# A change to a kernel

A Trainium2 kernel in raw Bass. Each change is traced through the code before it is run; then its result is given, and at the end why.

## The inputs

From the reference program:

~~~python
kernel_name = 'mk_xattn_seq_d2_seqx_r8_8b004c'
~~~

The reference program's inputs, by name, type and shape:

~~~text
x: float32 [4, 256, 160]
ctx_2048: float32 [4, 1601, 256]
fside_Bx4x4_0: float32 [4, 4, 4]
fside_S_0: float32 [256]
L0_xattn_w_q: float32 [160, 160]
L0_xattn_w_k: float32 [256, 160]
L0_xattn_w_v: float32 [256, 160]
L0_xattn_w_k_ip: float32 [256, 160]
L0_xattn_w_v_ip: float32 [256, 160]
L0_xattn_w_out: float32 [160, 160]
L0_xattn_b_out: float32 [160]
L1_xattn_W_q: float32 [160, 160]
L1_xattn_W_k: float32 [256, 160]
L1_xattn_W_v: float32 [256, 160]
L1_xattn_W_k_ip: float32 [256, 160]
L1_xattn_W_v_ip: float32 [256, 160]
L1_xattn_W_out: float32 [160, 160]
L1_xattn_b_out: float32 [160]
~~~

## The kernel

This version passes the check below. Parts that the changes do not touch are left out, as marked.

~~~python
from contextlib import ExitStack
import numpy as np
import concourse.bass as bass
from concourse import mybir
F32 = mybir.dt.float32
BF16 = mybir.dt.bfloat16
F16 = mybir.dt.float16
U32 = mybir.dt.uint32
ALU = mybir.AluOpType
ACT = mybir.ActivationFunctionType
AX = mybir.AxisListType
P = 128
B, S, D, C = 4, 256, 160, 256
H, DH = 20, 8
TOK = 1601
IP = (8, 4)
TXT = (TOK - IP[0], TOK - IP[1])
NT = (TOK + P - 1) // P
NPAD = NT * P
NK = 1600
PAIRS = H // 2
G = B * PAIRS
NH = S // P
U = B * NH
# ... lines 25 to 38 left out
def build(nc, x, ctx_in, bbox, spatial, w, consts, out):
    top = ExitStack()
    with top:
        def sbuf(name, shape, dt, stack=top):
            return stack.enter_context(nc.sbuf_tensor(name, shape, dt))
        KS = [nc.dram_tensor(f"k_parts_{l}", [H, B, 3, DH, NK], BF16).ap() for l in range(2)]
        QS = [nc.dram_tensor(f"q_parts_{l}", [H, 6, DH, B, S], BF16).ap() for l in range(2)]
        VS = [nc.dram_tensor("v_cols_0", [PAIRS, B, P, NT, 2 * VW[0]], F32).ap(),
              nc.dram_tensor("v_cols_1", [PAIRS, B, P, 2 * NT * 2 * VW[1]], F16).ap()]
        ps_x = top.enter_context(nc.psum_tensor("ps_x", [P, 2, 512], F32))
        ps_y = top.enter_context(nc.psum_tensor("ps_y", [P, 2, 512], F32))
        ps_t = top.enter_context(nc.psum_tensor("ps_t", [P, 2, 512], F32))
        ps_v = top.enter_context(nc.psum_tensor("ps_v", [P, 512], F32))
        ps_n = top.enter_context(nc.psum_tensor("ps_n", [P, 512], F32))
        banks = [ps_x[:, 0], ps_x[:, 1], ps_y[:, 0], ps_y[:, 1], ps_t[:, 0], ps_t[:, 1], ps_v[:, :], ps_n[:, :]]
        K = dict(
            ident=sbuf("ident", [P, P], F32), identb=sbuf("identb", [P, P], BF16), fold=sbuf("fold", [P, 2 * VW[0]], F32),
            xq=sbuf("xq", [P, U, D], F32),
            ipT=sbuf("ipT", [P, 2, B, IP[0]], F32),
            eh=sbuf("eh", [P, B, NT, XW], F16), el=sbuf("el", [P, B, NT, XW], F16),
            inv=sbuf("inv", [P, 3, B], F32),
            res=sbuf("res", [P, G * NH * 2 * VW[1]], F32),
            n2=sbuf("n2", [P, G, 4], F32),
            kb=sbuf("kb", [P, RING, NPAD], BF16),
            qb=sbuf("qb", [P, RING, 2 * S], BF16),
        )
        for layer in range(2):
            with ExitStack() as st:
                n = IP[layer]
                L = dict(
                    parts=(sbuf(f"qp0_{layer}", [P, 3, U * P], BF16, st), sbuf(f"qp1_{layer}", [D - P, 3, U * P], BF16, st)),
                    kq_loaded=[st.enter_context(nc.semaphore(f"kq_loaded_{m}_{layer}")) for m in range(RING)],
                    sent=[st.enter_context(nc.semaphore(f"sent_{m}_{layer}")) for m in range(2)],
                    wo=(sbuf(f"wo0_{layer}", [P, D], F32, st), sbuf(f"wo1_{layer}", [D - P, D], F32, st)),
                    bv=tuple(sbuf(f"bv{i}_{layer}", [b - a, B, D], F32, st) for i, (a, b) in enumerate(token_rows(layer))),
# ... lines 74 to 79 stand in the diff
                             v1_sent=st.enter_context(nc.semaphore("v1_sent")), v_sent=st.enter_context(nc.semaphore("v_sent")))
                    with ExitStack() as first:
                        e32 = sbuf("e32", [P, NT, C], F32, first)
                        ctx_loaded = first.enter_context(nc.semaphore("ctx_loaded"))
# ... lines 84 to 92 stand in the diff
CHUNK_AT = ({0: (1, 3), 2: (1, 4), 3: (1, 5), 5: (1, 6), 7: (1, 7), 8: (2, 0), 10: (2, 1), 11: (2, 2)},
            {0: (1, 1), 2: (1, 2), 3: (1, 3), 5: (1, 4), 6: (1, 5), 8: (1, 6), 9: (1, 7), 11: (2, 0)})
PRODUCTS_AT = {1: (0, 1), 2: (2, 3), 4: (4, 5), 7: (6, 7), 9: (8, 9), 10: (10, 11), 12: (12,)}
def send_cut_v(sp, VS, L, b):
    sp.dma_start(VS[1][:, bass.ds(b, 1)].rearrange("g b p n -> p b g n"), L["vcut"][:].rearrange("p g c t i n -> p g (c t i n)")).then_inc(L["v1_sent"], 16)
def load_pair(sp, K, L, layer, KS, QS, k, o, first=False):
    n = o % RING
    loaded = L["kq_loaded"][n]
    for i in range(2):
        for j, parts in K_RUNS:
            src = KS[bass.ds(2 * (k + o // B) + i, 1), o % B, 0:parts, :, 0:TXT[layer]].rearrange("h j d k -> (h j d) k")
            r0 = 48 * i + DH * j
            sp.dma_start(K["kb"][r0:r0 + DH * parts, n, 0:TXT[layer]], src).then_inc(loaded, 16)
    if first:
        sp.wait_ge(L["sent"][0], 16 * 6)
    for i in range(2):
        src = QS[bass.ds(2 * (k + o // B) + i, 1), :, :, o % B, :].rearrange("h j d q -> (h j d) q")
        sp.dma_start(K["qb"][48 * i:48 * i + 48, n, i * S:(i + 1) * S], src).then_inc(loaded, 16)
def result_of(K, layer):
    return K["res"][:, 0:G * NH * 2 * VW[layer]].rearrange("p (g h i v) -> p g h i v", g=G, h=NH, i=2)
def prepare(nc, K, L, banks, ctx_in, w, e32, ctx_loaded, KS, QS, VS):
    with ExitStack() as st:
        def sbuf(name, shape, dt):
            return st.enter_context(nc.sbuf_tensor(name, shape, dt))
        def sem(name):
            return st.enter_context(nc.semaphore(name))
# ... lines 119 to 127 left out
        wv = sbuf("wv", [P, 2, 2 * D + IP[1]], F32)
# ... lines 129 to 134 left out
        weights_in, init = sem("weights_in"), sem("init")
        pool_init = sem("pool_init")
        filled = [sem(f"filled_{n}") for n in range(8)]
        freed = [sem(f"freed_{n}") for n in range(8)]
        ip_done, k0_done, k1_done, k2_done = sem("ip_done"), sem("k0_done"), sem("k1_done"), sem("k2_done")
        k_sent = sem("k_sent")
        amax_done, amax_all, bits = sem("amax_done"), sem("amax_all"), sem("bits")
        vh_done = sem("vh_done")
        centred, exp_done, sm_step = sem("centred_0"), sem("exp_done_p"), sem("sm_step")
        smax = K["res"][:, RR * KC:RR * KC + U * H]
        ssum = K["n2"][:].rearrange("p g h -> p (g h)")[:, 0:U * H]
        eh_done, el_done = sem("eh_done"), sem("el_done")
# ... lines 147 to 149 left out
        with nc.Block() as block:
            @block.sync
            def _(sp):
                def load(b):
                    src = ctx_in[b] if isinstance(b, int) else ctx_in[bass.ds(b, 1)].rearrange("a t c -> (a t) c")
                    sp.dma_start(e32[:, 0:NT - 1, :], src[0:P * (NT - 1)].rearrange("(t p) c -> p t c", p=P)).then_inc(ctx_loaded, 16)
                    sp.dma_start(e32[0:LAST, NT - 1, :], src[P * (NT - 1):TOK]).then_inc(ctx_loaded, 16)
                def send(b):
                    if isinstance(b, int) and b == B - 1:
                        sp.wait_ge(k_sent, 16 * SENDS * (B - 1))
                        sp.wait_ge(pool_init, 6)
                        load_pair(sp, K, L, 0, KS[0], QS[0], 0, 0, first=True)
                    for m, r0, rows, l, h0 in KSEG:
                        sp.wait_ge(k2_done, KI * b + 4 * (m + 1))
                        sp.wait_ge(init, 1)
                        for part in range(3):
                            dst = KS[l][h0:h0 + rows // DH, bass.ds(b, 1), part]
# ... lines 167 to 169 left out
                    for j in range(2):
                        for part in range(3):
                            dst = KS[1][H - KREST // DH:H, bass.ds(b, 1), part].rearrange("h b d (g j k) -> h b d g j k", j=2, k=KC)[:, :, :, :, j]
# ... lines 173 to 185 left out
                def turn(b):
# ... lines 187 to 189 left out
                    load(b)
# ... lines 191 to 197 left out
            def _(pe):
                def batch(b, first):
                    def bank(n):
                        if n >= 8 or not first:
# ... lines 202 to 229 left out
                    for t in range(NT):
                        n = TR + KI + t
                        ps = bank(n)
                        for c in range(2):
                            last = pe.matmul(ps[:, 0:2 * D + IP[1]], ctxT[:, c, t * P:(t + 1) * P], wv[:, c, :],
# ... lines 235 to 239 left out
            def copy_transposed(eng, copy, b, n):
# ... lines 241 to 244 left out
                copy(dst, src).then_inc(freed[n], 1)
# ... lines 246 to 249 left out
            def v_pieces(n, t, rows):
                dots = banks[n % 8][0:rows, 2 * D:2 * D + IP[1]].unsqueeze(1).unsqueeze(1).to_broadcast([rows, PAIRS, 2, IP[1]])
# ... lines 252 to 255 left out
            def _(act):
                def batch(b, first):
                    for n in range(TR) if first else (1, 3, 4, 5):
                        copy_transposed(act, nc.scalar.copy, b, n)
                    if first:
                        act.wait_ge(centred, 1)
                        nc.scalar.activation(L["sc"][:], L["sc"][:], ACT.Exp).then_inc(exp_done, 1)
                    if not first:
                        act.wait_ge(k_sent, 16 * SENDS * b)
                    for n in range(KI):
                        m, kc = n // 4, n % 4
                        act.wait_ge(filled[(TR + n) % 8], fills(b, TR + n))
                        nc.scalar.copy(kp[:, m, 0, kc * KC:(kc + 1) * KC], banks[(TR + n) % 8][:, 0:KC]).then_inc(k0_done, 1)
# ... lines 269 to 276 left out
                    if not first:
                        act.wait_ge(v_sent, 16 * 2 * b)
                        act.wait_ge(L["v1_sent"], 16 * b)
                    for t in range(NT):
# ... lines 281 to 283 left out
                        nc.scalar.copy(vaug[0:rows, :, t, :, 0:DH], banks[n % 8][0:rows, 0:D].rearrange("p (g i d) -> p g i d", g=PAIRS, i=2))
# ... lines 285 to 292 left out
            def _(pool):
# ... lines 294 to 296 left out
                for l, ones in ((0, vaug[:, :, :, :, DH]), (1, vcut[:, :, 0, :, :, DH])):
                    rows = TXT[l] - P * (NT - 1)
                    nc.gpsimd.memset(ones[:, :, 0:NT - 1], 1.0)
                    last = nc.gpsimd.memset(ones[0:rows, :, NT - 1], 1.0)
# ... lines 301 to 325 left out
            def _(dve):
# ... lines 327 to 335 left out
                def link(ins):
# ... lines 337 to 339 left out
                centre(nc.vector, link, L, 0, L["mask"], smax).then_inc(centred, 1)
                def batch(b, first):
                    for n in () if first else (0, 2, 6):
                        copy_transposed(dve, nc.vector.tensor_copy, b, n)
                    if not first:
                        dve.wait_ge(filled[LASTF % 8], fills(b, LASTF) - 4)
                    tok = slice(IP[0] - IP[1], IP[0])
                    ip = K["ipT"][:, :, b, tok] if isinstance(b, int) else K["ipT"][:, :, bass.ds(b, 1), tok].rearrange("p c b n -> p c (b n)")
                    nc.vector.tensor_copy(wv[:, :, 2 * D:2 * D + IP[1]], ip).then_inc(ip_done, 1)
                    nc.vector.tensor_reduce(amax[:, 0:1], e32[:], AX.XY, ALU.max, apply_absolute_value=True).then_inc(amax_done, 1)
                    for n in range(KI):
# ... lines 351 to 354 left out
                        if not first or n >= RR:
# ... lines 356 to 360 left out
                        if n == 1:
                            dve.wait_ge(amax_all, b + 2)
                            if not first:
                                dve.wait_ge(el_done, 2 * b)
                                dve.wait_ge(freed[LASTF % 8], fills(b - 1, LASTF))
                            if first:
# ... lines 367 to 375 left out
                            nc.vector.tensor_scalar(field[:, 0], total[:], -1, 386, ALU.mult, ALU.add)
                            nc.vector.tensor_scalar(field[:, 1], total[:], -132, None, ALU.add).then_inc(bits, 1)
                            dve.wait_ge(bits, 6 * b + 5)
                            inv = K["inv"][:, :, b:b + 1] if isinstance(b, int) else K["inv"][:, :, bass.ds(b, 1)]
                            nc.vector.tensor_scalar(inv.bitcast(U32), field[:, 1].unsqueeze(2), 23, None, ALU.logical_shift_left)
                            nc.vector.tensor_scalar(scales[:], field[:, 0], 23, None, ALU.logical_shift_left).then_inc(bits, 1)
                            dve.wait_ge(bits, 6 * b + 6)
                        if n in (5, 6):
                            t0, t1, rows = ((0, NT - 1, P), (NT - 1, NT, TXT[1] - P * (NT - 1)))[n - 5]
                            dve.wait_ge(eh_done, 2 * b + n - 4)
                            nc.vector.scalar_tensor_tensor(out=context_part(K["el"], rows, b, t0, t1), in0=e32[0:rows, t0:t1, :],
                                                           scalar=scales[0:rows, 0:1].bitcast(F32),
                                                           in1=context_part(K["eh"], rows, b, t0, t1), op0=ALU.mult, op1=ALU.subtract).then_inc(el_done, 1)
                    if first:
                        dve.wait_ge(exp_done, 1)
                        link(normalise(nc.vector, link, L, 0, None, ssum))
                    for t in range(NT):
                        n = TR + KI + t
                        rows = min(P, TXT[1] - t * P)
                        dve.wait_ge(vh_done, NT * b + t + 1)
                        for which, dst, src in v_pieces(n, t, rows):
                            for i in range(2):
                                last = nc.vector.scalar_tensor_tensor(out=dst[1][:, :, i], in0=src[:, :, i],
                                                                      scalar=scales[0:rows, which:which + 1].bitcast(F32),
                                                                      in1=dst[0][:, :, i], op0=ALU.mult, op1=ALU.subtract)
                        last.then_inc(freed[n % 8], 1)
# ... lines 402 to 408 stand in the diff
        def sem(name):
            return st.enter_context(nc.semaphore(f"{name}_{layer}"))
        R1 = D - P
        n = IP[layer]
        W = H * n
        CH = ((0, P), (P, D))
        RC = token_rows(layer)
        tok = slice(IP[0] - n, IP[0])
        wq = w["wq"][layer]
        xT0, xT1 = sbuf("xT0", [P, U * P], F32), sbuf("xT1", [P, U * P], F32)
        qT = (sbuf("qT0", [P, U * P], F32), sbuf("qT1", [P, U * P], F32))
        w0, w1 = sbuf("wq0", [P, D], F32), sbuf("wq1", [P, D], F32)
        parts = L["parts"]
        r = (sbuf("qr0", [P, U * P], F32), sbuf("qr1", [R1, U * P], F32))
        wki, wvi = sbuf("wki", [P, 2, D], F32), sbuf("wvi", [P, 2, D], F32)
        bias = sbuf("bias", [P, D], F32)
        mask_k = (sbuf("mask_k0", [P, W], F32), sbuf("mask_k1", [R1, W], F32))
        mask_v = tuple(sbuf(f"mask_v{i}", [b - a, D], F32) for i, (a, b) in enumerate(RC))
        ip_rep = sbuf("ip_rep", [P, 2, B, W], F32)
        kip = (sbuf("kip0", [P, B, n], F32), sbuf("kip1", [R1, B, n], F32))
        bk = (sbuf("bk0", [P, B, H, n], F32), sbuf("bk1", [P, B, H, n], F32))
        w_in, loaded, padded = sem("w_in"), sem("loaded"), sem("padded")
        turned, xT_done, made, q_done = sem("turned"), sem("xT_done"), sem("made"), sem("q_done")
        cut = (sem("cut_0"), sem("cut_1"))
        rep_done, kip_made, kip_out, bk_done = sem("rep_done"), sem("kip_made"), sem("kip_out"), sem("bk_done")
        bv_made, bv_done, sc_made = sem("bv_made"), sem("bv_done"), sem("sc_made")
        if first:
            x, ctx_in, e32, ctx_loaded, bbox = first
            tokens = sbuf("tokens", [B * IP[0], C], F32)
            boxes = sbuf("boxes", [P, B, 4, 4], F32)
            grid = sbuf("grid", [P, 1 + NH], F32)
            cond = sbuf("cond", [P, 4, B, 4], F32)
            inside = sbuf("inside", [P, B, 4], F32)
# ... lines 442 to 448 stand in the diff
                def load(dst, src, signal=loaded):
                    sp.dma_start(dst, src).then_inc(signal, 16)
                if first:
                    load(K["ident"][:], consts["ident"], first_in)
                    for h in range(2):
                        load(K["xq"][:, h * NH * 2:(h + 1) * NH * 2], x[2 * h:2 * h + 2].rearrange("b (h p) c -> p (b h) c", p=P), first_in)
                    load(w0[:], wq[0:P], w_in)
                    load(w1[0:R1], wq[P:D], w_in)
                    for b in range(B):
                        load(tokens[b * IP[0]:(b + 1) * IP[0], :], ctx_in[b, TOK - IP[0]:TOK, :], first_in)
                if not first:
                    load(w0[:], wq[0:P], w_in)
                    load(w1[0:R1], wq[P:D], w_in)
                load(wki[:], w["wk_ip"][layer].rearrange("(c p) n -> p c n", p=P))
                load(wvi[:], w["wv_ip"][layer].rearrange("(c p) n -> p c n", p=P))
                if first:
                    load(e32[:, 0:NT - 1, :], ctx_in[0, 0:P * (NT - 1)].rearrange("(t p) c -> p t c", p=P), ctx_loaded)
                    sp.wait_ge(zeroed, 1)
                    load(e32[0:TOK - P * (NT - 1), NT - 1, :], ctx_in[0, P * (NT - 1):TOK, :], ctx_loaded)
                load(mask_k[0][:], consts[f"mask_k{layer}"][0:P])
                load(mask_k[1][:], consts[f"mask_k{layer}"][P:D])
                for i, (a, b) in enumerate(RC):
                    load(mask_v[i][:], consts[f"mask_v{layer}"][a:b])
                load(L["wo"][0][:], w["wo"][layer][0:P])
                load(L["wo"][1][:], w["wo"][layer][P:D])
                load(bias[:], w["bo"][layer].partition_broadcast(P))
                if first:
# ... lines 476 to 481 stand in the diff
                    for j, part in enumerate(Q_PART):
                        dst = QS[h0:h0 + nh, j].rearrange("h d b q -> h d (b q)")
                        load(dst, parts[m][:, part, :], L["sent"][m])
                    if layer and m == 0:
                        load_pair(sp, K, L, layer, KS, QS, 0, 0, first=True)
            @block.tensor
            def _(pe):
                if first:
                    pe.wait_ge(first_in, 16 * (3 + B))
                    for c in range(2):
                        last = pe.transpose(banks[7][:, c * B * IP[0]:(c + 1) * B * IP[0]], tokens[:, c * P:(c + 1) * P],
                                            K["ident"][0:B * IP[0], 0:B * IP[0]])
                    last.then_inc(ip_turned, 1)
                for u in range(U):
                    pe.transpose(banks[u // 4][:, (u % 4) * P:(u % 4 + 1) * P], K["xq"][:, u, 0:P], K["ident"][:])
                    last = pe.transpose(banks[2 + u // 4][0:R1, (u % 4) * P:(u % 4 + 1) * P], K["xq"][:, u, P:D], K["ident"][:])
                last.then_inc(turned, 1)
                pe.wait_ge(w_in, 32)
                pe.wait_ge(padded, 2 * (P // R1 - 1))
                pe.wait_ge(xT_done, 4)
                if first:
                    pe.wait_ge(ip_out, 1)
                for m, (c0, c1) in enumerate(CH):
                    for h in range(2):
                        ps = banks[4 + 2 * m + h][0:c1 - c0, :]
# ... lines 507 to 512 stand in the diff
                                         start=(c == 0), stop=(c == 1))
                last.then_inc(kip_made, 1)
                pe.wait_ge(rep_done, 1)
                pe.wait_ge(q_done, 2)
                for b in range(B):
                    for i, (r0, r1) in enumerate(RC):
                        for c in range(2):
                            last = pe.matmul(banks[2 + b][0:r1 - r0, i * D:(i + 1) * D], ip_rep[:, c, b, r0:r1], wvi[:, c, :],
                                             start=(c == 0), stop=(c == 1))
                    last.then_inc(bv_made, 1)
                pe.wait_ge(q_done, 4)
                pe.wait_ge(bk_done, 2)
                pe.wait_ge(bv_done, B)
                pe.wait_ge(padded, 4 * (P // R1 - 1))
                for u in range(U):
                    for i in range(2):
                        last = pe.matmul(banks[u][:, 0:W], qT[i][:, u * P:(u + 1) * P], bk[i][:, u // NH].rearrange("p h n -> p (h n)"),
                                         start=(i == 0), stop=(i == 1))
                    last.then_inc(sc_made, 1)
            @block.scalar
            def _(act):
                if first:
                    act.wait_ge(ip_turned, 1)
                    nc.scalar.copy(K["ipT"][:].rearrange("p c b n -> p (c b n)"), banks[7][:, 0:2 * B * IP[0]]).then_inc(ip_out, 1)
                act.wait_ge(turned, 1)
                for h in range(2):
                    nc.scalar.copy(xT0[:, h * 512:(h + 1) * 512], banks[h]).then_inc(xT_done, 1)
                for m in range(2):
                    for h in range(2):
# ... lines 542 to 547 stand in the diff
                    act.wait_ge(sc_made, u + 1)
                    nc.scalar.activation(L["sc"][:, u], banks[u][:, 0:W], ACT.Copy, scale=SCALE)
            @block.gpsimd
            def _(pool):
                for r0 in range(R1, P, R1):
                    nc.gpsimd.memset(xT1[r0:r0 + R1, :], 0.0).then_inc(padded, 1)
                    nc.gpsimd.memset(w1[r0:r0 + R1, :], 0.0).then_inc(padded, 1)
                for r0 in range(R1, P, R1):
                    nc.gpsimd.memset(qT[1][r0:r0 + R1, :], 0.0).then_inc(padded, 1)
                    nc.gpsimd.memset(bk[1][r0:r0 + R1].rearrange("p b h n -> p (b h n)"), 0.0).then_inc(padded, 1)
                pool.wait_ge(padded, 4 * (P // R1 - 1))
                pool.wait_ge(loaded, 16 * NLOAD)
                if first:
                    pool.wait_ge(first_in, 16 * (3 + B))
                nc.gpsimd.tensor_tensor(L["base"][:], K["xq"][:], bias[:].unsqueeze(1).to_broadcast([P, U, D]), ALU.add)
            def cut_parts(eng, m, q):
                steps = cut[m]
                eng.tensor_copy(parts[m][:, 0], q).then_inc(steps, 1)
                eng.wait_ge(steps, 1)
                eng.tensor_tensor(r[m][:], q, parts[m][:, 0], ALU.subtract).then_inc(steps, 1)
                eng.wait_ge(steps, 2)
                eng.tensor_copy(parts[m][:, 1], r[m][:]).then_inc(steps, 1)
                eng.wait_ge(steps, 3)
                eng.tensor_tensor(parts[m][:, 2], r[m][:], parts[m][:, 1], ALU.subtract).then_inc(steps, 1)
            @block.vector
            def _(dve):
                vec = nc.vector
                if first:
                    vec.memset(e32[64:P, NT - 1, :], 0.0).then_inc(zeroed, 1)
                dve.wait_ge(turned, 1)
                for h in range(2):
                    vec.tensor_copy(xT1[0:R1, h * 512:(h + 1) * 512], banks[2 + h][0:R1, :]).then_inc(xT_done, 1)
                if first:
                    dve.wait_ge(ip_out, 1)
                for c in range(2):
# ... lines 583 to 588 stand in the diff
                dve.wait_ge(kip_out, 2)
                for i in range(2):
                    rows = CH[i][1] - CH[i][0]
                    vec.tensor_tensor(bk[i][0:rows], kip[i][:].unsqueeze(2).to_broadcast([rows, B, H, n]),
                                      mask_k[i][:].rearrange("p (h n) -> p h n", n=n).unsqueeze(1).to_broadcast([rows, B, H, n]),
                                      ALU.mult).then_inc(bk_done, 1)
                for b in range(B):
                    dve.wait_ge(bv_made, b + 1)
                    for i, (r0, r1) in enumerate(RC):
                        last = vec.tensor_tensor(L["bv"][i][:, b, :], banks[2 + b][0:r1 - r0, i * D:(i + 1) * D], mask_v[i][:], ALU.mult)
                    last.then_inc(bv_done, 1)
                dve.wait_ge(q_done, 4)
                cut_parts(vec, 1, qT[1][0:R1])
                if first:
                    done = [0]
                    def link(ins):
                        done[0] += 1
                        ins.then_inc(dve_step, 1)
                        dve.wait_ge(dve_step, done[0])
                    dve.wait_ge(boxes_in, 48)
                    for h in range(NH):
                        for c, (coord, at, op) in enumerate(((0, 0, ALU.is_le), (1, 1 + h, ALU.is_le), (2, 0, ALU.is_ge), (3, 1 + h, ALU.is_ge))):
                            last = vec.tensor_scalar(cond[:, c], boxes[:, :, :, coord], grid[:, at:at + 1], None, op)
                        link(last)
                        link(vec.tensor_tensor(cond[:, 0:2], cond[:, 0:2], cond[:, 2:4], ALU.mult))
                        link(vec.tensor_tensor(inside[:], cond[:, 0], cond[:, 1], ALU.mult))
                        vec.tensor_scalar(L["mask"][:, h:U:NH, 0, 4:8], inside[:], -NEG, NEG, ALU.mult, ALU.add)
                        link(vec.tensor_reduce(covered[:], inside[:], AX.X, ALU.max))
                        link(vec.tensor_scalar(L["mask"][:, h:U:NH, 0, 0:4], covered[:].unsqueeze(2).to_broadcast([P, B, 4]), NEG, None, ALU.mult))
def attend(nc, K, L, layer, KS, QS, VSs, ps_x, ps_y, ps_t, ps_v, ps_n):
    with ExitStack() as st:
        def sbuf(name, shape, dt):
            return st.enter_context(nc.sbuf_tensor(f"{name}_{layer}", shape, dt))
        def sem(name):
            return st.enter_context(nc.semaphore(f"{name}_{layer}"))
# ... lines 624 to 641 left out
        ready = sem("ready")
        kq_loaded = L["kq_loaded"]
        v_loaded = [sem(f"v_loaded_{n}") for n in range(2)]
        chunk_made, chunk_max = sem("chunk_made"), sem("chunk_max")
        m1, m2, m3, m_parts = sem("m1"), sem("m2"), sem("m3"), sem("m_parts")
        m_turned, m_rows = sem("m_turned"), sem("m_rows")
        st_made, exp_done = sem("st_made"), sem("exp_done")
        if layer:
            half_done, low_done, norm_made, norm_out = sem("half_done"), sem("low_done"), sem("norm_made"), sem("norm_out")
            v_placed = sem("v_placed")
        else:
            acc_made, acc_out, turned, turned_out = sem("acc_made"), sem("acc_out"), sem("turned"), sem("turned_out")
# ... lines 654 to 677 left out
        with nc.Block() as block:
            @block.sync
            def _(sp):
                sp.wait_ge(ready, 2)
                def load(k, o):
                    s = 4 * k + o
                    sp.wait_ge(st_made, NT * (s - RING + 1))
                    sp.wait_ge(ready, 2)
                    load_pair(sp, K, L, layer, KS, QS, k, o)
# ... lines 687 to 693 left out
                for s in range(1, RING):
                    load_pair(sp, K, L, layer, KS, QS, 0, s)
# ... lines 696 to 700 left out
                with sp.Fori(1, G // 4, 1) as k:
                    for o in range(4):
                        load_v(k, o - 3)
                        load(k, o)
# ... lines 705 to 709 left out
            def _(pe):
# ... lines 711 to 742 left out
                def turn_result(k, o):
# ... lines 744 to 748 left out
                    for h in range(NH):
# ... lines 750 to 777 left out
                def unit(k, o, q):
# ... lines 779 to 786 left out
                    b, c0 = (o - 1) % B, (1, AT)[hh // NH]
# ... lines 788 to 812 left out
            def _(act):
                def step(k, o):
                    s = 4 * k + o
                    def unit_out(d, hh):
# ... lines 817 to 820 left out
                        i, h = hh // NH, hh % NH
# ... lines 822 to 830 left out
                        nc.scalar.copy(dst, ps[:, v0:v0 + cols]).then_inc(norm_out, 1)
                    unit_out(-2, 3)
                    if has(k, o, -2) and not layer:
                        act.wait_ge(acc_made, s - 1)
                        nc.scalar.copy(acc[:, o % 2, :], ps_v[:, 0:S]).then_inc(acc_out, 1)
                    for t in range(NT):
                        if t in (4, 7, 10):
                            unit_out(-1, t // 3 - 1)
                        if t == MAX_AT and has(k, o, 1):
                            act.wait_ge(m_turned, s + 2)
                            nc.scalar.copy(qb[KROWS:KROWS + 2, (o + 1) % RING, :], maxima_bank(o)).then_inc(m_rows, 1)
                        if has(k, o, 0):
# ... lines 843 to 851 left out
                            if layer and (t % 2 == 1 or t == NT - 1):
                                t0 = t - t % 2
                                act.wait_ge(exp_done, NT * s + t + 1)
                                nc.scalar.copy(ph[:, o % 2, t0:t + 1, :], pe32[:, 0, t0:t + 1, :]).then_inc(half_done, 1)
                        if t == 6 and not layer and has(k, o, -2):
# ... lines 857 to 859 left out
                            src = ps_n[:, 0:32 * NH].rearrange("p (h n) -> p h n", h=NH)[:, :, 0:2 * cols]
                            nc.scalar.copy(dst, src).then_inc(turned_out, 1)
# ... lines 862 to 920 left out
                            low(t // 2 - 1)
                    low(HALVES - 1)
                steps(dve, step)
def centre(vec, link, L, layer, extra, smax):
    n = IP[layer]
    sc = L["sc"]
    if layer:
        link(vec.tensor_tensor(sc[:], sc[:], extra[:].rearrange("p u h n -> p u (h n)"), ALU.add))
    else:
        for u in range(U):
            last = vec.tensor_tensor(sc[:, u].rearrange("p (h n) -> p h n", n=n), sc[:, u].rearrange("p (h n) -> p h n", n=n),
                                     extra[:, u].to_broadcast([P, H, n]), ALU.add)
        link(last)
    flat = sc[:].rearrange("p u (h n) -> p (u h) n", n=n)
    link(vec.tensor_reduce(smax[:], flat, AX.X, ALU.max))
    return vec.tensor_tensor(flat, flat, smax[:].unsqueeze(2).to_broadcast([P, U * H, n]), ALU.subtract)
def normalise(vec, link, L, layer, spat, ssum):
    n = IP[layer]
    flat = L["sc"][:].rearrange("p u (h n) -> p (u h) n", n=n)
    link(vec.tensor_reduce(ssum[:], flat, AX.X, ALU.add))
    link(vec.reciprocal(ssum[:], ssum[:]))
    if layer:
# ... lines 943 to 949 stand in the diff
        def sem(name):
            return st.enter_context(nc.semaphore(f"{name}_{layer}"))
# ... lines 952 to 958 stand in the diff
        text = sbuf("text", [P, U, D], F32)
        both = sbuf("both", [P, U, D], F32)
        oT = (sbuf("oT0", [P, U, P], F32), sbuf("oT1", [D - P, U, P], F32))
        dve_step = sem("dve_step")
        pT_made, pT_out0, o_made, o_out = sem("pT_made"), sem("pT_out0"), sem("o_made"), sem("o_out")
        pT_out1 = sem("pT_out1") if len(RC) > 1 else None
# ... lines 965 to 989 stand in the diff
                        sp.dma_start(out[b, h * P:(h + 1) * P, :], K["xq"][:, u, :]).then_inc(stored, 16)
                    sp.wait_ge(stored, 16 * U)
# ... lines 992 to 1003 stand in the diff
                        last = pe.transpose(banks[u][0:r1 - r0, i * P:(i + 1) * P], sc[:, u, r0:r1], K["ident"][:])
                    last.then_inc(pT_made, 1)
                for u in range(U):
                    pe.wait_ge(pT_out0, u + 1)
                    if len(RC) > 1:
                        pe.wait_ge(pT_out1, u + 1)
                    for i in range(len(RC)):
                        last = pe.matmul(banks[u][:, 0:D], pT[i][:, u, :], bv[i][:, u // NH, :], start=(i == 0), stop=(i == len(RC) - 1))
                    last.then_inc(o_made, 1)
                for u in range(U):
                    pe.wait_ge(o_out, u + 1)
                    for i, (a, b) in enumerate(CH):
                        last = pe.transpose(banks[u][0:b - a, i * P:(i + 1) * P], both[:, u, a:b], K["ident"][:])
                    last.then_inc(oT_made, 1)
                for u in range(U):
                    pe.wait_ge(oT_out0, u + 1)
                    pe.wait_ge(oT_out1, u + 1)
                    for i in range(2):
                        last = pe.matmul(banks[u][:, 0:D], oT[i][:, u, :], L["wo"][i][:], start=(i == 0), stop=(i == 1))
                    last.then_inc(y_made, 1)
            @block.scalar
# ... lines 1025 to 1032 stand in the diff
                    act.wait_ge(pT_made, u + 1)
                    nc.scalar.copy(pT[0][:, u, :], banks[u][0:RC[0][1], 0:P]).then_inc(pT_out0, 1)
                    if len(RC) > 1:
                        nc.scalar.copy(pT[1][:, u, :], banks[u][0:RC[1][1] - P, P:2 * P]).then_inc(pT_out1, 1)
                for u in range(U):
                    act.wait_ge(oT_made, u + 1)
                    nc.scalar.copy(oT[0][:, u, :], banks[u][:, 0:P]).then_inc(oT_out0, 1)
                    nc.scalar.copy(oT[1][:, u, :], banks[u][0:D - P, P:2 * P]).then_inc(oT_out1, 1)
            @block.vector
            def _(dve):
                done = [0]
                def link(ins):
                    done[0] += 1
                    ins.then_inc(dve_step, 1)
                    dve.wait_ge(dve_step, done[0])
                vec = nc.vector
# ... lines 1049 to 1056 stand in the diff
                    for b in range(B):
                        last = vec.tensor_scalar(ipn[:, b], ipn[:, b], K["inv"][:, 2, b:b + 1], SEM_SCALE, ALU.mult, ALU.mult)
                    link(last)
                    for b in range(B):
                        for h in range(NH):
                            g = slice(b, G, B)
                            last = vec.tensor_scalar(norm[:, g, h, :], root[:, g, h:4:NH], K["inv"][:, 0, b:b + 1], None, ALU.mult)
                    link(last)
                    link(vec.scalar_tensor_tensor(out=norm[:].rearrange("p g h i -> p (g h) i"), in0=sums, scalar=EPS,
                                                  in1=norm[:].rearrange("p g h i -> p (g h) i"), op0=ALU.mult, op1=ALU.max))
                    link(vec.reciprocal(norm[:], norm[:]))
                    for u in range(U):
                        b, h = u // NH, u % NH
                        g = slice(b, G, B)
                        dots = res[:, g, h, :, DH + 1:VW[1]]
                        last = vec.tensor_tensor(extra[:, u].rearrange("p (g i) n -> p g i n", i=2), dots,
                                                 norm[:, g, h, :].unsqueeze(3).to_broadcast([P, PAIRS, 2, n]), ALU.mult)
                    link(last)
                    for b in range(B):
                        e = extra[:, NH * b:NH * (b + 1)].rearrange("p u h n -> p (u h) n")
                        last = vec.tensor_tensor(e, e, ipn[:, b].unsqueeze(1).to_broadcast([P, NH * H, n]), ALU.mult)
# ... lines 1078 to 1084 stand in the diff
                        last = vec.tensor_scalar(rz[:, b:G:B], rz[:, b:G:B], K["inv"][:, 1, b:b + 1], None, ALU.mult)
                    link(last)
                for u in range(U):
                    b, h = u // NH, u % NH
                    g = slice(b, G, B)
                    last = vec.tensor_tensor(text[:, u].rearrange("p (g i d) -> p g i d", i=2, d=DH), res[:, g, h, :, 0:DH],
                                             rz[:, g, h, :].unsqueeze(3).to_broadcast([P, PAIRS, 2, DH]), ALU.mult)
                link(last)
                for u in range(U):
                    dve.wait_ge(o_made, u + 1)
                    vec.tensor_tensor(both[:, u, :], banks[u][:, 0:D], text[:, u, :], ALU.add).then_inc(o_out, 1)
                for u in range(U):
                    dve.wait_ge(y_made, u + 1)
                    vec.tensor_tensor(K["xq"][:, u, :], banks[u][:, 0:D], L["base"][:, u, :], ALU.add).then_inc(y_out, 1)
def kernel(**inputs):
    from concourse import bacc
    from concourse.bass_utils import run_bass_kernel_spmd
    nc = bacc.Bacc("TRN2", target_bir_lowering=False, num_devices=1)
    f = np.float32
    arrays, aps = {}, {}
    def give(name, a):
        a = np.ascontiguousarray(a)
        arrays[f"in_{name}"] = a
        aps[name] = nc.dram_tensor(f"in_{name}", a.shape, mybir.dt.from_np(a.dtype), kind="ExternalInput").ap()
# ... lines 1109 to 1120 left out
    give("c_ones", np.ones((P, P), f))
    give("c_fold", fold)
    give("c_grid", grid)
    for l in range(2):
        row, col = np.arange(D)[:, None] // DH, np.arange(H * IP[l])[None] // IP[l]
# ... lines 1126 to 1128 left out
    consts = {k[2:]: v for k, v in aps.items() if k.startswith("c_")}
# ... lines 1130 to 1136 left out
    build(nc, aps["x"], aps["ctx_2048"], aps["fside_Bx4x4_0"], aps["fside_S_0"], w, consts, out)
    r = run_bass_kernel_spmd(nc, [arrays], core_ids=[0])
    return r.results[0]["out_0"]
~~~

## The check

Each version is built for the chip and then run in the instruction-level simulator with its race detector on. The run must end, and the outputs must be finite and agree with the reference within bounds. A version can fail by a data race, a semaphore race, a deadlock, NaN or inf, wrong values, a read of memory that it has not written, or a refusal by the build. The simulator fills memory that was never written with NaN and refuses most reads of bytes that still belong to an earlier tile.

## Change 1, to the kernel above

~~~diff
--- before.py
+++ after.py
@@ -74,6 +74,9 @@
                     sc=sbuf(f"sc_{layer}", [P, U, H * n], F32, st),
                     base=sbuf(f"base_{layer}", [P, U, D], F32, st),
                 )
+                if layer:
+                    L.update(token_sq=sbuf("token_sq", [P, B, n], F32, st),
+                             spat=sbuf("spat", [P, NH], F32, st))
                 if not layer:
                     L.update(mask=sbuf("mask", [P, U, 1, n], F32, st), vaug=sbuf("vaug", [P, PAIRS, NT, 2, VW[0]], F32, st),
                              vcut=sbuf("vcut", [P, PAIRS, 2, NT, 2, VW[1]], F16, st),
@@ -84,9 +87,9 @@
                         queries(nc, K, L, 0, banks, w, consts, KS[0], QS[0], (x, ctx_in, e32, ctx_loaded, bbox))
                         prepare(nc, K, L, banks, ctx_in, w, e32, ctx_loaded, KS, QS, VS)
                 else:
-                    queries(nc, K, L, 1, banks, w, consts, KS[1], QS[1], None)
+                    queries(nc, K, L, 1, banks, w, consts, KS[1], QS[1], None, spatial)
                 attend(nc, K, L, layer, KS[layer], QS[layer], VS, ps_x, ps_y, ps_t, ps_v, ps_n)
-                close(nc, K, L, layer, banks, consts, spatial, out if layer else None)
+                close(nc, K, L, layer, banks, out if layer else None)
 def token_rows(layer):
     W = H * IP[layer]
     return ((0, min(P, W)),) + (((P, W),) if W > P else ())
@@ -402,7 +405,7 @@
                 batch(0, True)
                 with dve.Fori(1, B, 1) as b:
                     batch(b, False)
-def queries(nc, K, L, layer, banks, w, consts, KS, QS, first):
+def queries(nc, K, L, layer, banks, w, consts, KS, QS, first, spatial=None):
     with ExitStack() as st:
         def sbuf(name, shape, dt):
             return st.enter_context(nc.sbuf_tensor(f"{name}_{layer}", shape, dt))
@@ -442,7 +445,10 @@
             covered = sbuf("covered", [P, B], F32)
             boxes_in, dve_step, zeroed = sem("boxes_in"), sem("mask_step"), sem("zeroed")
             first_in, ip_turned, ip_out = sem("first_in"), sem("ip_turned"), sem("ip_out")
-        NLOAD = 7 + len(RC)
+        NLOAD = 7 + len(RC) + (NH + 1 if layer else 0)
+        if layer:
+            sq, ones = sbuf("sq", [P, 2, B, n], F32), sbuf("ones", [P, P], F32)
+            sq_done, sq_made = sem("sq_done"), sem("sq_made")
         with nc.Block() as block:
             @block.sync
             def _(sp):
@@ -476,6 +482,10 @@
                     load(boxes[:].rearrange("p b m c -> p (b m c)"), bbox.rearrange("b m c -> (b m c)").partition_broadcast(P), boxes_in)
                     load(grid[:], consts["grid"], boxes_in)
                     load(K["fold"][:], consts["fold"], boxes_in)
+                if layer:
+                    for h in range(NH):
+                        load(L["spat"][:, h:h + 1], spatial[h * P:(h + 1) * P].rearrange("(p o) -> p o", o=1))
+                    load(ones[:], consts["ones"])
                 for m in range(2):
                     sp.wait_ge(cut[m], 4)
                     h0, nh = ((0, P // DH), (P // DH, R1 // DH))[m]
@@ -507,6 +517,11 @@
                         pe.matmul(ps, w0[:, c0:c1], xT0[:, h * 512:(h + 1) * 512], start=True, stop=False)
                         pe.matmul(ps, w1[:, c0:c1], xT1[:, h * 512:(h + 1) * 512], start=False, stop=True).then_inc(made, 1)
                 pe.wait_ge(loaded, 16 * NLOAD)
+                if layer:
+                    pe.wait_ge(sq_done, 1)
+                    for c in range(2):
+                        last = pe.matmul(banks[0][:, P:P + B * n], ones[:], sq[:, c], start=(c == 0), stop=(c == 1))
+                    last.then_inc(sq_made, 1)
                 for i, (a, b) in enumerate(CH):
                     for c in range(2):
                         last = pe.matmul(banks[i][0:b - a, 0:B * n], wki[:, c, a:b], K["ipT"][:, c, :, tok],
@@ -542,6 +557,9 @@
                         act.wait_ge(made, 2 * m + h + 1)
                         nc.scalar.copy(qT[m][0:(P, R1)[m], h * 512:(h + 1) * 512], banks[4 + 2 * m + h][0:(P, R1)[m], :]).then_inc(q_done, 1)
                 act.wait_ge(kip_made, 1)
+                if layer:
+                    act.wait_ge(sq_made, 1)
+                    nc.scalar.copy(L["token_sq"][:].rearrange("p b n -> p (b n)"), banks[0][:, P:P + B * n])
                 for i, (a, b) in enumerate(CH):
                     nc.scalar.copy(kip[i][:].rearrange("p b n -> p (b n)"), banks[i][0:b - a, 0:B * n]).then_inc(kip_out, 1)
                 for u in range(U):
@@ -583,6 +601,8 @@
                     last = vec.tensor_copy(ip_rep[:, c].rearrange("p b (h n) -> p b h n", n=n),
                                            K["ipT"][:, c, :, tok].unsqueeze(2).to_broadcast([P, B, H, n]))
                 last.then_inc(rep_done, 1)
+                if layer:
+                    vec.tensor_tensor(sq[:], K["ipT"][:, :, :, tok], K["ipT"][:, :, :, tok], ALU.mult).then_inc(sq_done, 1)
                 dve.wait_ge(q_done, 2)
                 cut_parts(vec, 0, qT[0][:])
                 dve.wait_ge(loaded, 16 * NLOAD)
@@ -943,7 +963,7 @@
         s4 = ssum[:].rearrange("p (b h k) -> p b h k", b=B, h=NH)
         link(vec.tensor_tensor(s4, s4, spat[:].unsqueeze(1).unsqueeze(3).to_broadcast([P, B, NH, H]), ALU.mult))
     return vec.tensor_tensor(flat, flat, ssum[:].unsqueeze(2).to_broadcast([P, U * H, n]), ALU.mult)
-def close(nc, K, L, layer, banks, consts, spatial, out):
+def close(nc, K, L, layer, banks, out):
     with ExitStack() as st:
         def sbuf(name, shape, dt):
             return st.enter_context(nc.sbuf_tensor(f"{name}_{layer}", shape, dt))
@@ -952,7 +972,6 @@
         n = IP[layer]
         CH = ((0, P), (P, D))
         RC = token_rows(layer)
-        tok = slice(IP[0] - n, IP[0])
         sc, bv = L["sc"], L["bv"]
         pT = tuple(sbuf(f"pT{i}", [b - a, U, P], F32) for i, (a, b) in enumerate(RC))
         rz = sbuf("rz", [P, G, NH, 2], F32)
@@ -965,25 +984,17 @@
         oT_made, oT_out0, oT_out1 = sem("oT_made"), sem("oT_out0"), sem("oT_out1")
         y_made, y_out = sem("y_made"), sem("y_out")
         if layer:
-            NLOAD = NH + 1
-            shapes_in, stored = sem("shapes_in"), sem("stored")
-            root_done, sq_done, sq_made = sem("root_done"), sem("sq_done"), sem("sq_made")
+            stored, root_done = sem("stored"), sem("root_done")
             centred, exp_done, prob_done = sem("centred"), sem("exp_done"), sem("prob_done")
             extra = sbuf("extra", [P, U, H, n], F32)
             smax, ssum = sbuf("smax", [P, U * H], F32), sbuf("ssum", [P, U * H], F32)
             norm = sbuf("norm", [P, G, NH, 2], F32)
             root = sbuf("root", [P, G, 4], F32)
-            sq = sbuf("sq", [P, 2, B, n], F32)
-            ones = sbuf("ones", [P, P], F32)
             ipn = sbuf("ipn", [P, B, n], F32)
-            spat = sbuf("spat", [P, NH], F32)
         with nc.Block() as block:
             if layer:
                 @block.sync
                 def _(sp):
-                    for h in range(NH):
-                        sp.dma_start(spat[:, h:h + 1], spatial[h * P:(h + 1) * P].rearrange("(p o) -> p o", o=1)).then_inc(shapes_in, 16)
-                    sp.dma_start(ones[:], consts["ones"]).then_inc(shapes_in, 16)
                     for u in range(U):
                         sp.wait_ge(y_out, u + 1)
                         b, h = u // NH, u % NH
@@ -992,12 +1003,6 @@
             @block.tensor
             def _(pe):
                 if layer:
-                    pe.wait_ge(shapes_in, 16 * NLOAD)
-                    pe.wait_ge(sq_done, 1)
-                    for c in range(2):
-                        last = pe.matmul(banks[6][:, 0:B * n], ones[:], sq[:, c], start=(c == 0), stop=(c == 1))
-                    last.then_inc(sq_made, 1)
-                    pe.wait_ge(root_done, 2)
                     pe.wait_ge(prob_done, 1)
                 for u in range(U):
                     for i, (r0, r1) in enumerate(RC):
@@ -1025,8 +1030,7 @@
             def _(act):
                 if layer:
                     nc.scalar.activation(root[:], K["n2"][:], ACT.Sqrt).then_inc(root_done, 1)
-                    act.wait_ge(sq_made, 1)
-                    nc.scalar.activation(ipn[:].rearrange("p b n -> p (b n)"), banks[6][:, 0:B * n], ACT.Sqrt).then_inc(root_done, 1)
+                    nc.scalar.activation(ipn[:], L["token_sq"][:], ACT.Sqrt).then_inc(root_done, 1)
                     act.wait_ge(centred, 1)
                     nc.scalar.activation(sc[:], sc[:], ACT.Exp).then_inc(exp_done, 1)
                 for u in range(U):
@@ -1049,8 +1053,6 @@
                 res = result_of(K, layer)
                 sums = res.rearrange("p g h i v -> p (g h) i v")[:, :, :, DH]
                 if layer:
-                    vec.tensor_tensor(sq[:], K["ipT"][:, :, :, tok], K["ipT"][:, :, :, tok], ALU.mult).then_inc(sq_done, 1)
-                    dve.wait_ge(shapes_in, 16 * NLOAD)
                     dve.wait_ge(root_done, 2)
                     link(vec.tensor_scalar(ipn[:], ipn[:], EPS, None, ALU.max))
                     link(vec.reciprocal(ipn[:], ipn[:]))
@@ -1078,7 +1080,7 @@
                     link(last)
                     centre(vec, link, L, 1, extra, smax).then_inc(centred, 1)
                     dve.wait_ge(exp_done, 1)
-                    normalise(vec, link, L, 1, spat, ssum).then_inc(prob_done, 1)
+                    normalise(vec, link, L, 1, L["spat"], ssum).then_inc(prob_done, 1)
                 link(vec.reciprocal(rz[:].rearrange("p g h i -> p (g h) i"), sums))
                 if layer:
                     for b in range(B):
~~~

### Trace

1. The hunks in order.
   - `build`: for layer 1, `L` gains `token_sq` [128, 4, 4] F32 and `spat` [128, 2] F32 on `st`. `queries` is passed `spatial`; `close` loses `consts, spatial`.
   - `queries` signature: `spatial=None`.
   - `queries` setup: `NLOAD` grows by `NH + 1` in layer 1; `sq`, `ones`, `sq_done` and `sq_made` appear.
   - `queries` sync: two `spat` loads and one `ones` load, on `loaded`.
   - `queries` tensor: two matmuls into `banks[0][:, P:P + B * n]`.
   - `queries` scalar: a copy from bank 0 to `L["token_sq"]`.
   - `queries` vector: `sq` from `K["ipT"]`.
   - `close`: drops `tok`, the loads, `shapes_in`, `sq_done`, `sq_made`, the bank 6 matmuls and the wait `root_done, 2` on PE. The Sqrt of `ipn` reads `token_sq`. `normalise` gets `L["spat"]`.

2. Names and calls. `n = IP[layer]` is printed above the `L.update`, so `n` = 4 is bound in layer 1. The call `close(nc, K, L, layer, banks, out if layer else None)` matches the new signature in both layers. In the printed body of `close`, `consts`, `spatial`, `tok`, `NLOAD`, `shapes_in`, `sq` and `ones` have no remaining use. Layer 0 calls `queries` with nine positional arguments after `nc, K`, and `spatial` defaults to None, used only under `if layer`. This closes.

3. The `loaded` count. Layer 1 has W = 20·4 = 80, so `token_rows(1)` has one entry. Old loads on the default signal: `wki`, `wvi`, two `mask_k`, one `mask_v`, two `wo`, `bias`: 8 = 7 + 1. `w0` and `w1` go to `w_in`. New: two `spat` loads plus `ones`, giving 11, and `NLOAD` = 7 + 1 + 3 = 11. Waits are for 176, the sum of all increments. Every wait on `loaded` in PE, Pool and DVE is for that total, so no subset of increments can meet it. Layer 0: 7 + 2 = 9, unchanged.

4. Can the added loads sit behind a wait that needs them? They are issued before `sp.wait_ge(cut[m], 4)`. For m = 1 that wait needs DVE past `loaded`, but the loads have already been issued. No cycle through sync.

5. Can the PE wait `sq_done, 1` close a cycle? On DVE the `sq` product stands after the `ip_rep` copies and before `dve.wait_ge(q_done, 2)`. What precedes it waits only on `turned`, which PE signals early. PE then issues the `sq` matmuls and `kip` matmuls; ACT takes `kip_made` then `sq_made`, both from already issued PE work. Every dependency runs forward.

6. Who writes the matmul operands? `ones` lands under `loaded` ≥ 176, taken by PE just above. `sq[:]` is written whole, both chunks in one instruction, before `sq_done`. `K["ipT"]` comes from the layer 0 `queries` ACT copy, in an earlier block. Shapes: output [128, 16], stationary [128, 128], moving `sq[:, c]` [128, 4, 4]; fp32 into PSUM, as the `kip` matmuls beside it.

7. Bank 0 before the new write. The xT transposes fill 512 columns of banks 0 and 1; ACT reads them and increments `xT_done`, and DVE reads banks 2 and 3. PE took `xT_done, 4` before the query matmuls, so all those reads are finished. The ACT reads between, of banks 4 to 7, touch other banks. No collision on entry.

8. Does the `kip` matmul spoil the sum? It writes `banks[0][0:128, 0:16]` with `start=True`, while the sum lies in columns 128 to 143. The Trainium skill's PSUM page states that such a matmul clears the written bits over the whole 2 KiB bank and the quadrants written, and leaves the data. The `sq` group had both its matmuls (c = 0, 1) issued before, and MATMULs complete in program order, so no accumulation is open when the bits go. Nothing later accumulates on those columns before the copy. The data survives; the transposes packed four to a bank lean on the same rule.

9. Does ACT read bank 0 while PE writes it? ACT waits `kip_made, 1`, whose increment is on the last of the four `kip` matmuls, after every write to banks 0 and 1. Meanwhile PE may go on to `bv` in banks 2 to 5. PE returns to bank 0 only at the score matmuls, u = 0, after `bk_done, 2`. DVE gives that after `kip_out, 2`, and ACT gives `kip_out` on copies queued after the `token_sq` copy. The Trainium skill describes ScalarE's queue as strict FIFO. The unsignalled copy stands before two signalled ones, and the multi-instruction groups here with one increment on the last member need the same thing. Ordered.

10. The readers in `close`. `token_sq` is written by ACT in the `queries` block and read by ACT two `nc.Block()`s later; `L["sc"]`, also written by ACT with no increment there and next read by DVE in `close`, crosses the same boundary. `token_sq` covers all 16 columns on 128 partitions. `spat` is DMA-written, and DVE itself passed `loaded` = 176 in `queries`, so its bytes have landed before `normalise`. Both live on `st`, which encloses all three phases, so neither is freed in between.

11. Removed waits in `close`. PE drops `root_done, 2`, but keeps `prob_done, 1`, and DVE reaches that only after its own `root_done, 2`. Bank 6 is no longer used before the transposes, so its ACT read needs no guard. ACT still increments `root_done` twice: for `root`, then for `ipn`. DVE writes `ipn` only after 2. The `spat` read lost `shapes_in` and gained `loaded`.

12. Values. `token_sq` is the sum of squares over 256 channels, replicated over partitions by `ones`, the same quantity bank 6 held; Sqrt then clamp, reciprocal and scale are unchanged. Both Sqrt operands are [128, 4, 4] fp32 in SBUF.

13. Space: 72 B per partition through `attend`, 640 B more in `queries` for `sq` and `ones`, with the same removed from `close`. The growth is small and the total cannot be formed from the printed lines.

14. Weighing. The riskiest new access is the bank 0 sum, shared with the `kip` group and read by ACT; `kip_made` before the read, and `bk_done` through `kip_out` before the next write, close it. No fault remains in the printed lines, so the forecast is a run that ends with correct outputs.

Verdict before the run: it passes the check (chance of passing: 95 in 100).

### Result

The version passed the check.

## Why change 1 passed

A near version failed with a data race:

~~~text
PsumBankConflict: PSUM bank conflict (core 0): Activation READ(ps_x) and the earlier PE WRITE(ps_x) both use PSUM bank 0, partitions 0-31, and nothing orders them: the earlier instruction is PE instruction #2900 and engine Activation is only synchronized with PE instructions through #2898.
Prior Instruction I-3844 :  PE Matmult out=[dt.float32@ps_x_set+128:[[1024, 128], [1, 16]]] in=[dt.float32@sq_1_set+16:[[32, 128], [1, 16]], dt.float32@ones_1_set:[[128, 128], [1, 128]]] start_tensor_calc=False stop_tensor_calc=True tile_size=(128, 128) tile_position=(0, 0)  update:S[sq_made_1]++1
[cut]
~~~

From that version to this one:

~~~diff
--- before.py
+++ after.py
@@ -518,4 +518,9 @@
                         pe.matmul(ps, w1[:, c0:c1], xT1[:, h * 512:(h + 1) * 512], start=False, stop=True).then_inc(made, 1)
                 pe.wait_ge(loaded, 16 * NLOAD)
+                if layer:
+                    pe.wait_ge(sq_done, 1)
+                    for c in range(2):
+                        last = pe.matmul(banks[0][:, P:P + B * n], ones[:], sq[:, c], start=(c == 0), stop=(c == 1))
+                    last.then_inc(sq_made, 1)
                 for i, (a, b) in enumerate(CH):
                     for c in range(2):
@@ -523,9 +528,4 @@
                                          start=(c == 0), stop=(c == 1))
                 last.then_inc(kip_made, 1)
-                if layer:
-                    pe.wait_ge(sq_done, 1)
-                    for c in range(2):
-                        last = pe.matmul(banks[0][:, P:P + B * n], ones[:], sq[:, c], start=(c == 0), stop=(c == 1))
-                    last.then_inc(sq_made, 1)
                 pe.wait_ge(rep_done, 1)
                 pe.wait_ge(q_done, 2)
@@ -558,9 +558,9 @@
                         nc.scalar.copy(qT[m][0:(P, R1)[m], h * 512:(h + 1) * 512], banks[4 + 2 * m + h][0:(P, R1)[m], :]).then_inc(q_done, 1)
                 act.wait_ge(kip_made, 1)
-                for i, (a, b) in enumerate(CH):
-                    nc.scalar.copy(kip[i][:].rearrange("p b n -> p (b n)"), banks[i][0:b - a, 0:B * n]).then_inc(kip_out, 1)
                 if layer:
                     act.wait_ge(sq_made, 1)
                     nc.scalar.copy(L["token_sq"][:].rearrange("p b n -> p (b n)"), banks[0][:, P:P + B * n])
+                for i, (a, b) in enumerate(CH):
+                    nc.scalar.copy(kip[i][:].rearrange("p b n -> p (b n)"), banks[i][0:b - a, 0:B * n]).then_inc(kip_out, 1)
                 for u in range(U):
                     act.wait_ge(sc_made, u + 1)
~~~

The place most easily broken is PSUM bank 0, where the token sum (columns 128 to 143) and the `kip` product (columns 0 to 15) now share a bank between PE and ACT. In this version PE issues the sum first, and the last `kip` matmul carries `kip_made`. So `act.wait_ge(kip_made, 1)` covers every write to bank 0 before ACT reads it. The way back is closed too: the `token_sq` copy precedes the two copies that raise `kip_out`; DVE needs both for `bk_done`, and PE takes `pe.wait_ge(bk_done, 2)` before the score matmuls reuse bank 0.

The near version issued the sum after `last.then_inc(kip_made, 1)`, and ACT copied `kip` from bank 0 right after `kip_made`, with `sq_made` awaited only later. The message names that pair: PE #2900, the second sum matmul (it updates `sq_made_1`), against an ACT read of bank 0 synchronized only through #2898. Different columns do not help: the PSUM page says a collision goes by bank and 32-partition quadrant, whatever the address.

The `kip` group's `start=True` also comes between the sum and its read. By the same page it clears written bits, not data, and the sum's group has already ended.

On a chip. No chip run of this version is shown, and a pass in the simulator leaves that open.

The trace in hindsight. The forecast was right. Step 9 decided it, with the `kip_made` order, and step 8 closed the cleared bits. One number in step 2 is false: "Layer 0 calls `queries` with nine positional arguments after `nc, K`". The call passes `L, 0, banks, w, consts, KS[0], QS[0]` and the tuple, which is eight; `spatial` still defaults to None. The count of 11 loads, or 176, in step 3 holds. The pass settles for the checker the unsignalled `token_sq` copy in step 9 and the crossing from block to block in step 10. Step 13 formed no total; the build accepted the space.

To carry over. When a matmul group is moved into a PSUM bank and 32-partition quadrant that another group uses, check that the waits the reader takes before its first read there cover the last PE write there, directly or through another engine, whatever the columns, and that the reader's copies finish before PE writes there again.
